# A change to a kernel

A Trainium2 kernel in raw Bass. Each change is traced through the code before it is run; then its result is given, and at the end why.

## The inputs

The reference program's inputs, by name, type and shape:

~~~text
x: float32 [6250, 128]
src: int32 [106250]
dst: int32 [106250]
edge_weight: float32 [106250]
L0_gnn_W1l: float32 [128, 128]
L0_gnn_b1l: float32 [128]
L0_gnn_W1r: float32 [128, 128]
L0_gnn_W2l: float32 [128, 128]
L0_gnn_b2l: float32 [128]
L0_gnn_W2r: float32 [128, 128]
L1_gnn_W_conv: float32 [128, 64]
L1_gnn_b_conv: float32 [64]
L1_gnn_W_lin: float32 [64, 128]
L1_gnn_b_lin: float32 [128]
L2_gnn_W1: float32 [128, 128]
L2_gnn_b1: float32 [128]
L2_gnn_W2: float32 [128, 128]
L2_gnn_b2: float32 [128]
L3_gnn_batch_ptr: int32 [11]
L3_gnn_W: float32 [3, 4, 128, 128]
L3_gnn_bias: float32 [3, 128]
L3_gnn_gamma: float32 [3, 128]
L3_gnn_beta: float32 [3, 128]
~~~

## The kernel

This version passes the check below. Parts that the changes do not touch are left out, as marked.

~~~python
import concourse.bass as bass
from concourse import mybir
from contextlib import ExitStack
F32 = mybir.dt.float32
I32 = mybir.dt.int32
ALU = mybir.AluOpType
ACT = mybir.ActivationFunctionType
P = 128
N, D, E = 6250, 128, 106250
D1 = 64
TILES = -(-N // P)
LAST = N - (TILES - 1) * P
CHUNKS = 832
STEPS = CHUNKS + TILES - 1
CG = 7
FULL = E // P
REST = E - FULL * P
NQ = 16
AHEAD = 32
RING = 64
SUB = 8
BATCH = 4
BODY = 16
GT = 7
GROUPS = TILES // GT
PAD_DST = 1 << 20
EPS = 1e-5
HOPS = 3
LAYERS = 3
LINKS = 16
STAGES = 5
assert RING >= AHEAD + 32 and RING >= NQ + TILES - 1 and STEPS % BODY == 0
assert CHUNKS % RING == 0 and TILES % GT == 0
CHP = 36
STP = 39
MIX = 16
BIAS = 16
QS = 8
RB = 3
HOTS = 27
HB = 3
LEAD, TRAIL = 6, 8
GAP = 4
SLOTS = 6
UNIT = 4
ZQ = 4
STG = 14
FH = 5
assert STP % HB == 0 and HOTS % HB == 0 and 2 * MIX + 4 == CHP and CHP + 3 == STP
KINDS = [0, 1, 2, 3, 4] + ["hop1", "hop2", "hop3"] * LAYERS
def last_step(c):
    return c if c < MIX else 2 * c - MIX + 1 if c < MIX + 3 else c + 3
def step_of(i):
    if i < MIX:
        return i, 0, True
    if i < MIX + 6:
        return MIX + (i - MIX) // 2, (i - MIX) % 2, (i - MIX) % 2 == 0
    return i - 3, 1, True
class Split:
    def __init__(self, sparse, dense, chunk0):
        self.sparse, self.dense = sparse, dense
        self.ns = sum(sparse)
        assert self.ns + sum(dense) == TILES and not any(w % 2 for w in sparse) and set(dense[:-1]) == {4}
        self.pairs = self.ns // 2
        self.batches = self.pairs * STP // HB
        self.mm = sum(dense) * TILES
        self.beats = self.mm // 11
        self.edge0 = chunk0 * P
        self.lane = CHUNKS - chunk0
        self.lap = self.lane // QS
        assert self.lane % QS == 0
        order = [(-(-sum(dense[:k + 1]) * TILES * self.beats // self.mm) - 1, 0, self.ns + 4 * k, w, k)
                 for k, w in enumerate(dense)]
        order += [(self.beat_of(sum(sparse[:q + 1]) // 2 * STP // HB - 1), 1, sum(sparse[:q]), w, q)
                  for q, w in enumerate(sparse)]
        self.order = sorted(order)
        self.ng = len(order)
        self.rank = {(o[1], o[4]): r for r, o in enumerate(self.order)}
        self.turns = [self.order[0][0] + 1]
        for o in self.order[1:]:
            self.turns.append(max(o[0] + 1, self.turns[-1] + GAP))
        self.zeros = 7 * (len(dense) - 1) + -(-TILES // (28 if dense[-1] == 1 else 7))
    def beat_of(self, batch):
        return LEAD + batch * (self.beats - LEAD - TRAIL) // self.batches
    def batches_by(self, beat):
        return sum(self.beat_of(i) <= beat for i in range(self.batches))
    def moved_on(self, r):
        return min(self.batches_by(self.turns[r] + 1), self.batches) + FH
    def group(self, pair):
        q = 0
        while sum(self.sparse[:q + 1]) <= 2 * pair:
            q += 1
        return q
EARLY = Split([4, 4, 2], [4] * 9 + [3], 160)
LATE = Split([4, 4, 4, 4, 2], [4] * 7 + [3], 296)
SPLITS = [EARLY] * 5 + [LATE] * 9
FROM = [SPLITS[max(a - 1, 0)] for a in range(STG)]
GROUP0 = [sum(p.ng for p in SPLITS[:a]) for a in range(STG + 1)]
BATCH0 = [sum(p.batches for p in SPLITS[:a]) for a in range(STG + 1)]
PAIR0 = [sum(p.pairs for p in SPLITS[:a]) for a in range(STG + 1)]
BEAT0 = [sum(p.beats for p in SPLITS[:a]) for a in range(STG + 1)]
UNIT0 = [sum(len(SPLITS[i].dense) * FROM[i].ng for i in range(a)) for a in range(STG + 1)]
DENSE = [(a, k) for a in range(STG) for k in range(len(SPLITS[a].dense))]
SPARSE = [(a, q) for a in range(STG) for q in range(len(SPLITS[a].sparse))]
DENSE_AT = {g: i for i, g in enumerate(DENSE)}
SPARSE_AT = {g: i for i, g in enumerate(SPARSE)}
MOST = max(p.pairs for p in SPLITS)
NS = 2 * MOST
RBLOCKS = -(-MOST // RB)
LAPS = min(EARLY.lap, LATE.lap)
WINDOW = 26
def turning(beat):
    return [(a, r) for a in range(STG) if 0 <= beat - BEAT0[a] < 2 * SPLITS[a].beats
            for r in range(SPLITS[a].ng) if BEAT0[a] + SPLITS[a].turns[r] == beat]
def unit_turn(a, k, u):
    return UNIT0[a] + k * FROM[a].ng + u
def ln_turn(a, r):
    return sum(SPLITS[i].ng for i in (1, 2, 4, 7, 10) if i < a) + (r * 2 if a == STG - 1 else r)
def xo_turn(a, r):
    return sum(SPLITS[i].ng for i in (0, 1, 2, 3, 4, 7, 10) if i < a) + r
ROWS = ["L0_gnn_b1l", "L0_gnn_b2l", "L1_gnn_b_lin", "L2_gnn_b1", "L2_gnn_b2"]
SQUARE = ["L0_gnn_W1l", "L0_gnn_W1r", "L0_gnn_W2l", "L0_gnn_W2r"]
def program(nc, A, out):
    ctx = ExitStack()
    with ctx:
        def sb(name, shape, dt=F32):
            return ctx.enter_context(nc.sbuf_tensor(name, shape, dt))
        def pb(name, shape):
            return ctx.enter_context(nc.psum_tensor(name, shape, F32))
        def sem(name):
            return ctx.enter_context(nc.semaphore(name))
        tables = [nc.dram_tensor(f"table{i}", (TILES * P, D), F32, kind="Internal").ap() for i in range(2)]
        table = tables[0]
        dst_pad = nc.dram_tensor("dst_pad", (CG * P, P), F32, kind="Internal").ap()
        wgt_pad = nc.dram_tensor("wgt_pad", (CG * P, P), F32, kind="Internal").ap()
        src_pad = nc.dram_tensor("src_pad", (CG * P, P), F32, kind="Internal").ap()
        counts = nc.dram_tensor("counts", (len(EARLY.dense) * P, TILES * 512), F32, kind="Internal").ap()
        weights = nc.dram_tensor("weights", (len(LATE.dense) * P, TILES * 512), F32, kind="Internal").ap()
        x_kept = nc.dram_tensor("x_kept", (TILES, P, D), F32, kind="Internal").ap().rearrange("t p d -> p t d")
        xres = sb("xres", [P, TILES, D])
        hcur = sb("hcur", [P, TILES, D])
        outacc = xres
        acc = sb("acc", [P, TILES, D])
        degs = sb("degs", [P, TILES, 2])
        rcnt = sb("rcnt", [P, TILES])
        dinv = sb("dinv", [P, 2, TILES])
        dtmp = sb("dtmp", [P, 2, TILES])
        dmask = sb("dmask", [P, 2, TILES])
        ring_f = sb("ring_f", [P, CHP, D])
        tabs = ring_f[:, :, :].rearrange("p c d -> p (c d)")
        src_idx = tabs[:, 0:CG * P].bitcast(I32)
        dst_rel = tabs[:, CG * P:2 * CG * P]
        wgt = tabs[:, 2 * CG * P:3 * CG * P]
        slot_row = tabs[0:1, 3 * CG * P:4 * CG * P].bitcast(I32)
        tile_row = tabs[0:1, 4 * CG * P:5 * CG * P].bitcast(I32)
        flag = sb("flag", [1, 4])
        flag_i = sb("flag_i", [1, 4], I32)
        first_dst = sb("first_dst", [1, 2], I32)
        same = sb("same", [P, 1])
        lane_idx = [sb("count_idx", [P, EARLY.lane], I32), sb("wgt_idx", [P, LATE.lane], I32)]
        lane_val = [sb("count_val", [P, EARLY.lane]), sb("wgt_val", [P, LATE.lane])]
        f_src = sb("f_src", [P, MOST * CHP], I32)
        f_wgt = sb("f_wgt", [P, MOST * CHP])
        f_dst = sb("f_dst", [P, MOST, STP])
        begun = sb("begun", [P, NS + 1])
        fits = sb("fits", [1, 4, MOST])
        fit = sb("fit", [1, 1])
        spare_i = sb("spare_i", [P, 3], I32)
        spare = sb("spare", [P, 2])
        off_f = sb("off_f", [P, 4, RBLOCKS])
        off_i = sb("off_i", [P, RBLOCKS], I32)
        d2sq = sb("d2sq", [P, TILES])
        room = sb("room", [P, SLOTS, UNIT * 512])
        rflat = room[:, :, :].rearrange("p s n -> p (s n)")
        ring = rflat[:, 0:RING * D].rearrange("p (r d) -> p r d", d=D)
        tb = rflat[:, RING * D:RING * D + GT * D].rearrange("p (t d) -> p t d", d=D)
        t = rflat[:, (RING + GT) * D:(RING + 2 * GT) * D].rearrange("p (t d) -> p t d", d=D)
        stage = sb("stage", [P, RING], I32)
        hot = sb("hot", [P, HOTS, P])
        zz = sb("zz", [P, 4 * GT, D])
        zin = zz[:, 0:2 * GT, :]
        zT = zz[:, 2 * GT:4 * GT, :]
        zflat = zz[:, :, :].rearrange("p t d -> p (t d)")
        z4 = zz[:, 0:4, :]
        zT4 = [zz[:, 4:8, :], zz[:, 8:12, :]]
        hT4 = [zz[:, 12:16, :], zz[:, 16:20, :]]
        t4 = [zz[:, 20:24, :], zz[:, 24:28, :]]
        stats = sb("stats", [P, GT, 6])
        mv = sb("mv", [P, GT, 2])
        sd = sb("sd", [P, GT])
        rstd = sb("rstd", [P, GT])
        w0 = sb("w0", [P, 4, D])
        wc = sb("wc", [P, D1])
        wlin = sb("wlin", [D1, D])
        bc = sb("bc", [D1, 1])
        w2 = sb("w2", [P, 2, D])
        w3 = sb("w3", [P, LAYERS * (HOPS + 1), D])
        rows = sb("rows", [P, len(ROWS), D])
        rows3 = sb("rows3", [P, 3, LAYERS, D])
        ident = sb("ident", [P, P])
        zero_col = sb("zero_col", [P, 1, 1])
        ones = sb("ones", [P, P])
        iota_i = sb("iota_i", [P, P], I32)
        iota = sb("iota", [P, P])
        ci = sb("ci", [P, CG], I32)
        cf = sb("cf", [P, CG])
        number = sb("number", [P, CG])
        chunk_col = sb("chunk_col", [P, CG])
        chunk_idx = sb("chunk_idx", [P, CG], I32)
        base_col = sb("base_col", [P, CG])
        flat = hcur[:, :, :].rearrange("p t d -> p (t d)")
        ge = flat[:, 0:CG * STEPS].rearrange("p (k s) -> p k s", k=CG)
        oflat = acc[:, :, :].rearrange("p t d -> p (t d)")
        step_f = oflat[:, 0:STEPS]
        step_i = oflat[:, 896:896 + STEPS].bitcast(I32)
        chunk_f = oflat[0:1, 1792:1792 + STEPS]
        chunk_i = oflat[0:1, 2688:2688 + STEPS].bitcast(I32)
        tile_f = oflat[0:1, 3584:3584 + STEPS]
        dnat_i = rflat[:, 0:896].bitcast(I32).rearrange("p (k e) -> p k e", k=CG)
        snat_i = rflat[:, 896:1792].bitcast(I32).rearrange("p (k e) -> p k e", k=CG)
        wnat = rflat[:, 1792:2688].rearrange("p (k e) -> p k e", k=CG)
        dnat = rflat[:, 2688:3584].rearrange("p (k e) -> p k e", k=CG)
        snat = rflat[:, 3584:4480].rearrange("p (k e) -> p k e", k=CG)
        dstep = rflat[:, 4480:5376].rearrange("p (k e) -> p k e", k=CG)
        wstep = rflat[:, 5376:6272].rearrange("p (k e) -> p k e", k=CG)
        wraw = rflat[:, 6272:6784].rearrange("p (w d) -> p w d", w=4)
        lanes = [[rflat[:, 6784 + i * EARLY.lane:6784 + i * EARLY.lane + p.lane] for i in range(7)] for p in (EARLY, LATE)]
        below = lanes[0][3][:, 0:3 * P]
        rows_f = oflat[:, 4480:4480 + 3 * RBLOCKS * P].rearrange("p (w k e) -> p w k e", w=3, k=RBLOCKS)
        pstep = [pb(f"pstep{i}", [P, 512]) for i in range(2)]
        pwide = pb("pwide", [P, 3072])
        pT = pwide[:, 0:2048]
        pO = pwide[:, 2048:3072]
        dense_bank = [pwide[:, i * 512:(i + 1) * 512] for i in range(2)]
        t_bank = [pwide[:, 1024 + i * 512:1536 + i * 512] for i in range(2)]
        o_bank = [pwide[:, 2048 + i * 512:2560 + i * 512] for i in range(2)]
        def names(text):
            return [sem(n) for n in text.split()]
        (in_edges, in_x, in_w, g_const, v_nat, pad_out, p_walk, v_walk, walk_dma, v_steps, p_tabs, v_tabs,
         v_chain, a_deg) = names(
            "in_edges in_x in_w g_const v_nat pad_out p_walk v_walk walk_dma v_steps p_tabs v_tabs v_chain a_deg")
        landed = [sem(f"landed{q}") for q in range(NQ)]
# ... lines 243 to 255 left out
        v_begun, off_ready, fast_rows, p_fast, v_x, in_h, fast_go = names(
            "v_begun off_ready fast_rows p_fast v_x in_h fast_go")
        chunk_in = [sem(f"chunk_in{c}") for c in range(CHP)]
        unit_in = [sem(f"unit_in{i}") for i in range(SLOTS)]
        (unit_used, hot_built, batch_done, x_rdy, rows_out, z_done, f_zt_ps, f_zt_done, f_h_ps, f_h_done,
         lin_done, po_done, f_var, f_sd, xo_rdy, fin_rdy, f_chain, f_kept, f_back, f_out) = names(
            "unit_used hot_built batch_done x_rdy rows_out z_done f_zt_ps f_zt_done f_h_ps f_h_done "
            "lin_done po_done f_var f_sd xo_rdy fin_rdy f_chain f_kept f_back f_out")
        pool_go, pe_go, act_go, dve_go, sp_go = names("pool_go pe_go act_go dve_go sp_go")
        DEG = STEPS
# ... lines 266 to 272 left out
            def step(self, a):
                return a * self.steps + (STEP0 + DEG)
            def added(self, a):
                return a * (self.steps + 1) + (ACC0 + DEG + 1)
            def built(self, a):
                return a * (self.steps // BATCH + 2) + (DEG // BATCH + 2)
        def ways(eng, name, fast_of, program_of):
            reg = eng.alloc_register(f"{name}_flag")
            eng.wait_ge(v_flag, 1)
            eng.load([reg], flag_i[0:1, 0:1])
            spread = eng.snap(reg, min_val=0, max_val=1)
            with eng.If(spread > 0):
                fast_of()
            with eng.Else():
                program_of(Way())
        def zero(eng, split, matrix_, zeroed, deep):
            for i in range(split.zeros):
                if i >= deep:
                    eng.wait_ge(zeroed[i % deep], i // deep * 16)
                g, h = divmod(i, 7)
                of = matrix_[min(g, len(split.dense) - 1) * P:(min(g, len(split.dense) - 1) + 1) * P, :]
                if split.dense[-1] > 1 or g < len(split.dense) - 1:
                    eng.dma_start(of[:, h * 3584:(h + 1) * 3584], zflat).then_inc(zeroed[i % deep], 16)
                else:
                    of = of.rearrange("p (b n) -> p b n", n=512)[:, h * 28:min(h * 28 + 28, TILES), 0:P]
                    eng.dma_start(of, zz[:, 0:min(28, TILES - h * 28), :]).then_inc(zeroed[i % deep], 16)
        def wait_zeroed(eng, split, zeroed, deep):
            for q in range(deep):
                eng.wait_ge(zeroed[q], (split.zeros + deep - 1 - q) // deep * 16)
        def x_of(a):
            return hcur if a % 2 == 0 else acc
        def tiles_v(a):
            return tables[a % 2].rearrange("(t p) d -> p t d", p=P)
        def stages(eng, way, stage_of):
            for a in range(STAGES):
                stage_of(way, a, a, None)
            with eng.Fori(0, LAYERS) as layer:
                for k in range(HOPS):
                    stage_of(way, layer * HOPS + (STAGES + k), "hop" + str(k + 1), layer)
        def scale_of(kind):
            return rcnt[:, :] if kind in (0, 1) else dinv[:, 0, :] if kind in (2, 3, 4) else dinv[:, 1, :]
        def uses_h(kind):
            return kind in (0, 1, "hop1")
        block = ctx.enter_context(nc.Block())
        @block.sync
        def _(sp):
# ... lines 319 to 330 left out
            sp.dma_start(dst_pad.rearrange("(k p) e -> p k e", p=P), dnat).then_inc(pad_out, 16)
            sp.dma_start(wgt_pad.rearrange("(k p) e -> p k e", p=P), wnat).then_inc(pad_out, 16)
            sp.dma_start(src_pad.rearrange("(k p) e -> p k e", p=P), snat).then_inc(pad_out, 16)
            for i, p in enumerate((EARLY, LATE)):
                sp.dma_start(first_dst[:, i:i + 1], d[p.edge0:p.edge0 + 1].rearrange("(p e) -> p e", p=1)).then_inc(lanes_in, 16)
            sp.wait_ge(pad_out, 48)
            def lane_load(to, pad, p, by):
                flat_pad = pad.rearrange("c e -> (c e)")
                sp.dma_start(to, flat_pad[p.edge0 + by:p.edge0 + by + p.lane * P].rearrange("(p t) -> p t", p=P)
                             ).then_inc(lanes_in, 16)
            lane_load(lanes[0][0], dst_pad, EARLY, 0)
            lane_load(lanes[0][1], dst_pad, EARLY, LAPS)
            lane_load(lanes[0][2], src_pad, EARLY, 0)
            lane_load(lane_val[1][:, :], wgt_pad, LATE, 0)
            sp.wait_ge(v_x, 1)
            sp.dma_start(hcur[:, 0:TILES - 1, :],
                         A["x"][0:(TILES - 1) * P, :].rearrange("(t p) d -> p t d", p=P)).then_inc(in_h, 16)
            sp.dma_start(hcur[0:LAST, TILES - 1, :], A["x"][(TILES - 1) * P:N, :]).then_inc(in_h, 16)
            def fast():
                sp.wait_ge(lanes_ready, 1)
                lane_load(lanes[1][0], dst_pad, LATE, 0)
                lane_load(lanes[1][2], src_pad, LATE, 0)
                wait_zeroed(sp, EARLY, zeroed_counts, ZQ)
                zero(sp, LATE, weights, zeroed_weights, 1)
                sp.wait_ge(fast_go, 1)
                sp.wait_ge(lanes_ready, 2)
                for a in range(STG):
                    m = weights if a >= STAGES else counts
                    for q in range(QS):
                        if a == 0:
                            sp.wait_ge(scattered[q], EARLY.lap * 16)
                        if a == STAGES:
                            sp.wait_ge(scattered[q], (EARLY.lap + LATE.lap) * 16)
                    for k, w in enumerate(SPLITS[a].dense):
                        of = m[k * P:(k + 1) * P, :].rearrange("p (b n) -> p b n", n=512)
                        for u in range(FROM[a].ng):
                            n = unit_turn(a, k, u)
                            first, nb = FROM[a].order[u][2], FROM[a].order[u][3]
                            if n >= SLOTS:
                                sp.wait_ge(unit_used, n - SLOTS + 1)
                            if a == STG - 1 and k == 0 and u == SLOTS:
                                sp.dma_start(x_of(a + 1)[:, :, :], x_kept).then_inc(f_back, 16)
                            to = room[:, n % SLOTS, 0:nb * w * P].rearrange("p (b n) -> p b n", b=nb)
                            sp.dma_start(to, of[:, first:first + nb, 0:w * P]).then_inc(unit_in[n % SLOTS], 16)
                sp.wait_ge(f_out, (LATE.ng + (LATE.dense[-1] > 1)) * 16)
            def whole(way):
                sp.wait_ge(in_h, 32)
                sp.wait_ge(in_x, 32)
                sp.dma_start(table_v, xres[:, :, :]).then_inc(x_copied, 16)
                def dense(way, a, kind, layer):
                    rows_in = {0: hcur, 1: acc, 2: acc, 3: acc, "hop1": ring, "hop2": ring}.get(kind)
                    with sp.Fori(0, GROUPS) as g:
                        sp.wait_ge(tb_ready, a * GROUPS + g + 1)
                        sp.sem_inc(sp_go, 1)
                        from_ = tb[:, :, :] if rows_in is None else rows_in[:, bass.ds(g * GT, GT), :]
                        sp.dma_start(table_v[:, bass.ds(g * GT, GT), :], from_).then_inc(table_done, 16)
                        if rows_in is None:
                            sp.wait_ge(table_done, (a * GROUPS + g + 1) * 16)
                            sp.sem_inc(tb_free, 1)
                    if rows_in is not None:
                        sp.wait_ge(table_done, (a + 1) * (GROUPS * 16))
                        sp.sem_inc(tb_free, GROUPS)
                    if kind == 4:
                        sp.dma_start(x_kept, hcur[:, :, :]).then_inc(kept, 16)
                stages(sp, way, dense)
                total = STAGES + LAYERS * HOPS
                sp.wait_ge(tb_ready, total * GROUPS)
                for g in range(GROUPS):
                    sl = slice(g * GT, (g + 1) * GT)
                    sp.dma_start(xres[:, sl, :], x_kept[:, sl, :]).then_inc(back[g], 16)
                for g in range(GROUPS):
                    sp.wait_ge(tb_ready, total * GROUPS + g + 1)
                    lo, hi = g * GT, min((g + 1) * GT, TILES - 1)
                    sp.dma_start(out_v[:, lo:hi, :], acc[:, lo:hi, :]).then_inc(out_done, 16)
                sp.dma_start(out[(TILES - 1) * P:N, :], acc[0:LAST, TILES - 1, :]).then_inc(out_done, 16)
                sp.wait_ge(out_done, (GROUPS + 1) * 16)
            ways(sp, "sp", fast, whole)
        @block.gpsimd
        def _(pool):
            pool.iota(iota_i[:, :], pattern=[[1, P]], base=0, channel_multiplier=0).then_inc(g_const, 1)
            pool.iota(ci[:, :], pattern=[[P, CG]], base=0, channel_multiplier=1).then_inc(g_const, 1)
            pool.iota(step_i, pattern=[[1, STEPS]], base=0, channel_multiplier=0).then_inc(g_const, 1)
            pool.memset(ones[:, :], 1.0).then_inc(g_const, 1)
            pool.memset(ident[:, :], 0.0).then_inc(g_const, 1)
            pool.wait_ge(g_const, 5)
            pool.affine_select(out=ident[:, :], in_=ident[:, :], compare_op=ALU.not_equal, fill=1.0, base=0,
                               pattern=[[-1, P]], channel_multiplier=1).then_inc(g_const, 1)
            pool.wait_ge(pad_out, 48)
            pool.wait_ge(v_walk, 1)
            for k in range(CG):
                for rows_, pad in ((dstep, dst_pad), (wstep, wgt_pad)):
                    pool.indirect_dma_start(out=rows_[:, k, :], out_offset=None, in_=pad[:, :],
                                            in_offset=bass.IndirectOffsetOnAxis(ap=chunk_idx[:, k:k + 1], axis=0)
                                            ).then_inc(walk_dma, 16)
            pool.wait_ge(off_ready, 1)
            for k in range(RBLOCKS):
                n = min(RB, MOST - k * RB) * CHP
                for w, pad in enumerate((dst_pad, src_pad, wgt_pad)):
                    runs = pad.rearrange("c (e a) -> (c e) a", a=1)
                    pool.indirect_dma_start(out=rows_f[0:n, w, k, :], out_offset=None, in_=runs[:, :],
                                            in_offset=bass.IndirectOffsetOnAxis(ap=off_i[0:n, k:k + 1], axis=0)
                                            ).then_inc(fast_rows, 16)
            def scatter(which, i):
                m = (counts, weights)[which].rearrange("s (n a) -> (s n) a", a=1)
                r, q = divmod(i, QS)
                done = which * EARLY.lap + r
                if done:
                    pool.wait_ge(scattered[q], done * 16)
                    pool.wait_ge(scattered[(q + 1) % QS], (done + (q == QS - 1)) * 16)
                at = q * (EARLY, LATE)[which].lap + r
                pool.indirect_dma_start(
                    out=m, out_offset=bass.IndirectOffsetOnAxis(ap=lane_idx[which][:, at:at + 1], axis=0),
                    in_=lane_val[which][:, at:at + 1], in_offset=None,
                    compute_op=ALU.add).then_inc(scattered[q], 16)
            def fast():
                pool.wait_ge(lanes_ready, 1)
                wait_zeroed(pool, EARLY, zeroed_counts, ZQ)
                for i in range(EARLY.lane):
                    scatter(0, i)
                wait_zeroed(pool, LATE, zeroed_weights, 1)
                pool.wait_ge(fast_go, 1)
                pool.wait_ge(lanes_ready, 2)
                quota = -(-LATE.lane // STAGES)
                for a, p in enumerate(SPLITS):
                    rows_from = A["x"] if a == 0 else tables[a % 2]
                    if a:
                        pool.wait_ge(rows_out, GROUP0[a] * 16)
                    put = 0
                    for c in range(p.pairs * CHP):
                        pair, slot = divmod(c, CHP)
                        if slot % 4 == 0 and PAIR0[a] + pair > 0:
                            freed = (PAIR0[a] + pair - 1) * STP + last_step(slot + 3)
                            pool.wait_ge(batch_done, freed // HB + 1)
                        pool.indirect_dma_start(out=ring_f[:, slot, :], out_offset=None, in_=rows_from[:, :],
                                                in_offset=bass.IndirectOffsetOnAxis(ap=f_src[:, c:c + 1], axis=0)
                                                ).then_inc(chunk_in[slot], 16)
                        while a < STAGES and put * p.pairs * CHP < (c + 1) * (quota - WINDOW):
                            scatter(1, a * quota + put)
                            put += 1
                    while a < STAGES and put < quota:
                        if a * quota + put < LATE.lane:
                            scatter(1, a * quota + put)
                        put += 1
            def whole(way):
                stages(pool, way, gather)
            def gather(way, a, kind, layer):
                if kind == 0:
                    pool.wait_ge(v_tabs, 1)
                    pool.wait_ge(x_copied, 16)
                else:
                    pool.wait_ge(table_done, a * (GROUPS * 16))
                    pool.sem_inc(pool_go, 1)
                def lap(it, n):
                    for s in range(0, n, SUB):
                        pool.wait_ge(pe_step, way.step(a) + it * RING + (s + SUB - NQ))
                        if s % NQ == 0:
                            pool.wait_ge(idx_staged, a * (way.chunks // NQ) + it * (RING // NQ) + (s // NQ + 1))
                        pool.sem_inc(pool_go, 1)
                        for c in range(s, s + SUB):
                            pool.indirect_dma_start(out=ring[:, c, :], out_offset=None, in_=table[:, :],
                                                    in_offset=bass.IndirectOffsetOnAxis(ap=stage[:, c:c + 1], axis=0)
                                                    ).then_inc(landed[c % NQ], 16)
                laps, rest = divmod(way.chunks, RING)
                with pool.Fori(0, laps) as it:
                    lap(it, RING)
                if rest:
                    lap(laps, rest)
            ways(pool, "pool", fast, whole)
        @block.scalar
        def _(act):
            for i, n in enumerate(SQUARE):
                act.dma_start(wraw[:, i, :], A[n]).then_inc(in_w, 16)
            act.dma_start(wc[:, :], A["L1_gnn_W_conv"]).then_inc(in_w, 16)
            act.dma_start(wlin[:, :], A["L1_gnn_W_lin"]).then_inc(in_w, 16)
            act.dma_start(bc[:, :], A["L1_gnn_b_conv"].rearrange("(n a) -> n a", a=1)).then_inc(in_w, 16)
            act.dma_start(w2[:, 0, :], A["L2_gnn_W1"]).then_inc(in_w, 16)
            act.dma_start(w2[:, 1, :], A["L2_gnn_W2"]).then_inc(in_w, 16)
            act.dma_start(w3[:, :, :], A["L3_gnn_W"].rearrange("l k i o -> i (l k) o")).then_inc(in_w, 16)
            for i, n in enumerate(ROWS):
                act.dma_start(rows[:, i, :], A[n].partition_broadcast(P)).then_inc(in_w, 16)
            for i, n in enumerate(("bias", "gamma", "beta")):
                act.dma_start(rows3[:, i, :, :], A["L3_gnn_" + n].partition_broadcast(P)).then_inc(in_w, 16)
            act.wait_ge(v_nat, 4)
            zero(act, EARLY, counts, zeroed_counts, ZQ)
            act.wait_ge(v_steps, 2)
            act.activation(dtmp[:, :, :], dtmp[:, :, :], ACT.Sqrt).then_inc(a_deg, 1)
            def fast():
                act.wait_ge(fast_go, 1)
                wait_zeroed(act, LATE, zeroed_weights, 1)
                for a in range(STG):
                    for r in range(SPLITS[a].ng):
                        post(a, r)
            def post(a, r):
                kind, G, p = KINDS[a], GROUP0[a] + r, SPLITS[a]
                _, sparse_, first, w, k = p.order[r]
                bank = pstep[SPARSE_AT[a, k] % 2] if sparse_ else dense_bank[DENSE_AT[a, k] % 2]
                cols = slice(first, first + w)
                x_to = x_of(a + 1)
                if sparse_:
                    act.wait_ge(batch_done, BATCH0[a] + sum(p.sparse[:k + 1]) // 2 * STP // HB)
                else:
                    act.wait_ge(unit_used, unit_turn(a, k + 1, 0))
                if kind in ("hop1", "hop2"):
                    for j in range(w):
                        ins = act.activation(x_to[:, first + j, :], bank[:, j * P:(j + 1) * P], ACT.Copy,
                                             scale=d2sq[:, first + j:first + j + 1])
                    ins.then_inc(x_rdy, 1)
                scale = scale_of(kind)
                if r == 0 and a:
                    act.wait_ge(lin_done, G - 1)
                for j in range(w):
                    ins = act.activation(z4[:, j, :], bank[:, j * P:(j + 1) * P], ACT.Copy,
                                         scale=scale[:, first + j:first + j + 1])
                ins.then_inc(z_done, 1)
                if kind in ("hop1", "hop2"):
                    act.wait_ge(x_rdy, G + 1)
                    act.dma_start(tiles_v(a + 1)[:, cols, :], x_to[:, cols, :]).then_inc(rows_out, 16)
                act.wait_ge(f_zt_ps, G + 1)
                if G >= 2:
                    act.wait_ge(lin_done, G - 1)
                ins = act.activation(zT4[G % 2][:, 0:w, :].rearrange("p t d -> p (t d)"), t_bank[0][:, 0:w * P], ACT.Copy)
                if uses_h(kind):
                    ins = act.activation(hT4[G % 2][:, 0:w, :].rearrange("p t d -> p (t d)"), t_bank[1][:, 0:w * P], ACT.Copy)
                ins.then_inc(f_zt_done, 1)
                if kind == 2:
                    act.wait_ge(f_h_ps, r + 1)
                    act.activation(hT4[G % 2][0:D1, 0:w, :].rearrange("p t d -> p (t d)"), t_bank[1][0:D1, 0:w * P],
                                   ACT.Relu, bias=bc[:, :]).then_inc(f_h_done, 1)
                if kind in (1, 2, 4, "hop3"):
                    act.wait_ge(f_var, ln_turn(a, r) + 1)
                    act.activation(sd[:, 0:w], sd[:, 0:w], ACT.Sqrt).then_inc(f_sd, 1)
                if a == STG - 1:
                    act.wait_ge(f_var, ln_turn(a, r) + 2)
                    act.activation(sd[:, 0:w], sd[:, 0:w], ACT.Sqrt).then_inc(f_sd, 1)
                    act.wait_ge(fin_rdy, r + 1)
                    if first + w == TILES:
                        act.dma_start(out[(TILES - 1) * P:N, :], x_to[0:LAST, TILES - 1, :]).then_inc(f_out, 16)
                        cols = slice(first, TILES - 1)
                    if cols.stop > first:
                        act.dma_start(out_v[:, cols, :], x_to[:, cols, :]).then_inc(f_out, 16)
                    return
                if kind in ("hop1", "hop2"):
                    return
                act.wait_ge(xo_rdy, xo_turn(a, r) + 1)
                if kind == 0:
                    ins = act.activation(x_to[:, cols, :], t4[G % 2][:, 0:w, :], ACT.Relu)
                else:
                    after = dinv[:, 1, :] if kind in (4, "hop3") else dinv[:, 0, :]
                    for j in range(w):
                        if kind == 3:
                            ins = act.activation(x_to[:, first + j, :], t4[G % 2][:, j, :], ACT.Relu,
                                                 scale=after[:, first + j:first + j + 1])
                        else:
                            ins = act.activation(x_to[:, first + j, :], xres[:, first + j, :], ACT.Copy,
                                                 scale=after[:, first + j:first + j + 1])
                ins.then_inc(x_rdy, 1)
                if kind == 4:
                    act.dma_start(x_kept[:, cols, :], xres[:, cols, :]).then_inc(f_kept, 16)
                act.wait_ge(x_rdy, G + 1)
                act.dma_start(tiles_v(a + 1)[:, cols, :], x_to[:, cols, :]).then_inc(rows_out, 16)
            def whole(way):
                stages(act, way, dense)
                with act.Fori(0, GROUPS) as g:
                    root(act, g + (3 + LAYERS) * GROUPS)
            def dense(way, a, kind, layer):
                if kind == 0:
                    act.wait_ge(v_tabs, 1)
                    wait_zeroed(act, EARLY, zeroed_counts, ZQ)
                def quarter(a, it, q):
                    act.wait_ge(pe_step, way.step(a) + it * RING + ((q + 1) * NQ - RING))
                    act.sem_inc(act_go, 1)
                    act.activation(stage[:, q * NQ:(q + 1) * NQ], src_idx[:, bass.ds(it * RING + q * NQ, NQ)],
                                   ACT.Copy).then_inc(idx_staged, 1)
                def first_lap(a):
                    for q in range(RING // NQ):
                        quarter(a, 0, q)
# ... lines 607 to 616 left out
                def scaled(g):
                    for j in range(GT):
                        ins = act.activation(zin[:, j, :], acc[:, bass.ds(g * GT + j, 1), :], ACT.Copy,
                                             scale=scale[:, bass.ds(g * GT + j, 1)])
                    if uses_h(kind):
                        ins = act.activation(zin[:, GT:2 * GT, :], (xres if kind == 0 else hcur)[:, bass.ds(g * GT, GT), :],
                                             ACT.Copy)
                    ins.then_inc(z_ready, 1)
                def transposed(g):
                    act.wait_ge(zt_ps, a * GROUPS + g + 1)
                    act.sem_inc(act_go, 1)
                    for lo in range(0, n, 4):
                        hi = min(lo + 4, n)
                        last = act.activation(zT[:, lo:hi, :].rearrange("p t n -> p (t n)"),
                                              pT[:, lo * P:hi * P], ACT.Copy)
                    last.then_inc(zt_ready, 1)
                def hidden(g):
                    if kind == 2:
                        act.wait_ge(h64_ps, g + 1)
                        act.sem_inc(act_go, 1)
                        for lo, hi in ((0, 4), (4, 7)):
                            last = act.activation(zT[0:D1, GT + lo:GT + hi, :].rearrange("p t n -> p (t n)"),
                                                  pT[0:D1, lo * P:hi * P], ACT.Relu, bias=bc[:, :])
                        last.then_inc(h64_ready, 1)
                def norm(g):
                    first = {1: 0, 2: 1, 4: 2}.get(kind)
                    if first is not None:
                        root(act, first * GROUPS + g)
                    if kind == "hop3":
                        root(act, (layer + 3) * GROUPS + g)
# ... lines 647 to 662 left out
            def root(act, n):
                act.wait_ge(var_ready, n + 1)
                act.sem_inc(act_go, 1)
                act.activation(sd[:, :], sd[:, :], ACT.Sqrt).then_inc(sd_ready, 1)
            ways(act, "act", fast, whole)
        @block.tensor
        def _(pe):
# ... lines 670 to 684 left out
            last.then_inc(p_tabs, 1)
            pe.wait_ge(in_w, 16 * (10 + len(ROWS) + 3))
            for i in range(4):
                last = pe.transpose(pstep[0][:, i * P:(i + 1) * P], wraw[:, i, :], ident[:, :])
# ... lines 689 to 704 left out
            for w in range(3):
                for k in range(RBLOCKS):
                    n = min(RB, MOST - k * RB) * CHP
                    last = pe.transpose(pwide[:, w * 512 + k * RB * CHP:w * 512 + k * RB * CHP + n], rows_f[0:n, w, k, :],
                                        ident[0:n, 0:n])
            last.then_inc(p_fast, 1)
# ... lines 711 to 721 left out
            def step(way, a, it, j, gathers):
                if j % BATCH == 0:
                    pe.wait_ge(hot_ready, way.built(a) + it * (BODY // BATCH) + (j // BATCH + 1))
                    pe.wait_ge(acc_done, way.added(a) + it * BODY + (j - (BATCH - 1)))
                if gathers:
                    pe.wait_ge(landed[j % NQ], (a * (way.chunks // NQ) + it + j // NQ + 1) * 16)
                pe.sem_inc(pe_go, 1)
                slot = pe.snap(slots[j], min_val=0, max_val=RING - 1)
                pe.matmul(pstep[j // BATCH % 2][:, j % BATCH * D:(j % BATCH + 1) * D], hot[:, j, :],
                          ring[:, bass.ds(slot, 1), :], start=True, stop=True).then_inc(pe_step, 1)
            def load_slots(it):
                for q in range(0, BODY, 4):
                    pe.load(slots[q:q + 4], slot_row[0:1, bass.ds(it * (BODY) + q, 4)])
            def walk(way, a, gathers, lo, hi):
                with pe.Fori(lo, hi) as it:
                    load_slots(it)
                    for j in range(BODY):
                        step(way, a, it, j, gathers)
            def fast():
                pe.wait_ge(fast_go, 1)
                pe.wait_ge(in_h, 32)
                for a, p in enumerate(SPLITS):
                    batch = 0
                    for b in range(p.beats):
                        for m in range(b * p.mm // p.beats, (b + 1) * p.mm // p.beats):
                            sweep(a, p, m)
                        posts(BEAT0[a] + b)
                        while batch < p.batches and p.beat_of(batch) == b:
                            for n in range(HB):
                                edges(a, p, batch, n)
# ... lines 752 to 754 left out
            def posts(beat):
                for g in turning(beat - 2):
                    if KINDS[g[0]] == 2:
                        mixed(*g)
                for g in turning(beat):
                    turned(*g)
                for g in turning(beat - 1):
                    if KINDS[g[0]] == 2:
                        hidden(*g)
                    else:
                        mixed(*g)
            def sweep(a, p, m):
                k = min(m // (4 * TILES), len(p.dense) - 1)
                w, at = p.dense[k], DENSE_AT[a, k]
                o, j = divmod(m - 4 * TILES * k, w)
                u = 0
                while o >= FROM[a].order[u][3]:
                    o -= FROM[a].order[u][3]
                    u += 1
                first, nb, n = FROM[a].order[u][2], FROM[a].order[u][3], unit_turn(a, k, u)
                bank = dense_bank[at % 2]
                begins, ends = m == 4 * TILES * k, m == 4 * TILES * k + w * TILES - 1
                if begins and at >= 2:
                    b, kb = DENSE[at - 2]
                    pe.wait_ge(z_done, GROUP0[b] + SPLITS[b].rank[0, kb] + 1)
                if o == 0 and j == 0:
                    if k == 0 and a:
                        pe.wait_ge(x_rdy, GROUP0[a - 1] + u + 1)
                    pe.wait_ge(unit_in[n % SLOTS], (n // SLOTS + 1) * 16)
                own = KINDS[a] in (2, 3, 4)
                ins = pe.matmul(bank[:, j * P:(j + 1) * P], room[:, n % SLOTS, (o * w + j) * P:(o * w + j + 1) * P],
                                x_of(a)[:, first + o, :], start=begins, stop=ends and not own)
                if ends and own:
                    for i in range(w):
                        ins = pe.matmul(bank[:, i * P:(i + 1) * P], ident[:, :], x_of(a)[:, p.ns + 4 * k + i, :],
                                        start=False, stop=i == w - 1)
                if o == nb - 1 and j == w - 1:
                    ins.then_inc(unit_used, 1)
            def edges(a, p, batch, n):
                pair, i = divmod(batch * HB + n, STP)
                c, side, fresh = step_of(i)
                q = p.group(pair)
                first, w, at = sum(p.sparse[:q]), p.sparse[q], SPARSE_AT[a, q]
                j = 2 * pair + side - first
                bank = pstep[at % 2]
                begins, ends = 2 * pair == first and i == 0, 2 * pair + 2 == first + w and i == STP - 1
                own = KINDS[a] in (2, 3, 4)
                if n == 0:
                    pe.wait_ge(hot_built, BATCH0[a] + batch + 1)
                if begins and at >= 2:
                    b, qb = SPARSE[at - 2]
                    pe.wait_ge(z_done, GROUP0[b] + SPLITS[b].rank[1, qb] + 1)
                if fresh:
                    pe.wait_ge(chunk_in[c], (PAIR0[a] + pair + 1) * 16)
                ins = pe.matmul(bank[:, j * P:(j + 1) * P], hot[:, ((BATCH0[a] + batch) * HB + n) % HOTS, :],
                                ring_f[:, c, :], start=begins, stop=ends and not own)
                if ends and own:
                    for i in range(w):
                        ins = pe.matmul(bank[:, i * P:(i + 1) * P], ident[:, :], x_of(a)[:, first + i, :],
# ... lines 814 to 816 left out
            def turned(a, r):
                G, first, w = GROUP0[a] + r, SPLITS[a].order[r][2], SPLITS[a].order[r][3]
                pe.wait_ge(z_done, G + 1)
                for j in range(w):
                    ins = pe.transpose(t_bank[0][:, j * P:(j + 1) * P], z4[:, j, :], ident[:, :])
                if uses_h(KINDS[a]):
                    h = xres if KINDS[a] == "hop1" else x_of(a)
                    for j in range(w):
                        ins = pe.transpose(t_bank[1][:, j * P:(j + 1) * P], h[:, first + j, :], ident[:, :])
                ins.then_inc(f_zt_ps, 1)
            def hidden(a, r):
                G, w = GROUP0[a] + r, SPLITS[a].order[r][3]
                pe.wait_ge(f_zt_done, G + 1)
                pe.matmul(t_bank[1][0:D1, 0:w * P], wc[:, :], zT4[G % 2][:, 0:w, :].rearrange("p t d -> p (t d)"),
                          start=True, stop=True).then_inc(f_h_ps, 1)
            def mixed(a, r):
                G, w, kind = GROUP0[a] + r, SPLITS[a].order[r][3], KINDS[a]
                layer = (a - STAGES) // HOPS
                pe.wait_ge(f_zt_done, G + 1)
# ... lines 836 to 854 left out
                ins.then_inc(lin_done, 1)
            def dense(way, a, kind, layer):
                walk(way, a, True, 0, CHUNKS // NQ)
                walk(way, a, False, CHUNKS // NQ, STEPS // NQ)
                n = 2 * GT if uses_h(kind) else GT
                with pe.Fori(0, GROUPS) as g:
# ... lines 861 to 891 left out
                    last.then_inc(o_ps, 1)
            ways(pe, "pe", fast, lambda way: stages(pe, way, dense))
        @block.vector
        def _(dve):
            V = nc.vector
            count = [0]
            def link(ins):
                count[0] += 1
                ins.then_inc(v_chain, 1)
                dve.wait_ge(v_chain, count[0])
# ... lines 902 to 1005 left out
            link(V.tensor_tensor(fits[:, 2, :], fits[:, 2, :], fits[:, 3, :], ALU.mult))
            link(V.tensor_scalar(fits[:, 3, :], fits[:, 1, :], float(CHP * P), None, ALU.is_le))
            link(V.tensor_tensor(fits[:, 2, :], fits[:, 2, :], fits[:, 3, :], ALU.mult))
            link(V.reduce_sum(fit[:, :], fits[:, 2, :], axis=mybir.AxisListType.X))
            link(V.tensor_scalar(off_f[:, 0, 0:1], number[:, 0:1], float(CHP), None, ALU.is_ge))
            link(V.tensor_scalar(off_f[:, 0, 1:2], number[:, 0:1], float(2 * CHP), None, ALU.is_ge))
            link(V.tensor_tensor(off_f[:, 0, 2:3], off_f[:, 0, 0:1], off_f[:, 0, 1:2], ALU.add))
            link(V.tensor_scalar(off_f[:, 0, 2:3], off_f[:, 0, 2:3], float(-CHP), None, ALU.mult))
            link(V.tensor_tensor(off_f[:, 0, 2:3], off_f[:, 0, 2:3], number[:, 0:1], ALU.add))
            link(V.tensor_scalar(off_f[:, 0, 2:3], off_f[:, 0, 2:3], float(P), None, ALU.mult))
# ... lines 1016 to 1052 left out
            dve.wait_ge(p_fast, 1)
            V.tensor_copy(f_src[:, :], pwide[:, 512:512 + MOST * CHP])
            V.tensor_copy(f_wgt[:, :], pwide[:, 1024:1024 + MOST * CHP])
            for p in range(MOST):
                V.tensor_scalar(f_dst[:, p, 0:MIX + 3], pwide[:, p * CHP:p * CHP + MIX + 3], float(2 * p * P), None,
                                ALU.subtract)
                V.tensor_scalar(f_dst[:, p, MIX + 3:STP], pwide[:, p * CHP + MIX:(p + 1) * CHP], float((2 * p + 1) * P), None,
                                ALU.subtract)
            tiles = [dve.alloc_register(f"dve_tile{j}") for j in range(SUB)]
            def build(it, j, weighted):
                i = it * BODY + j
                if weighted:
                    return V.tensor_scalar(hot[:, j % BODY, :], iota[:, :], dst_rel[:, bass.ds(i, 1)],
                                           wgt[:, bass.ds(i, 1)], ALU.is_equal, ALU.mult)
                return V.tensor_scalar(hot[:, j % BODY, :], iota[:, :], dst_rel[:, bass.ds(i, 1)], None, ALU.is_equal)
            def walk_start(weighted):
                for j in range(2 * BATCH):
                    ins = build(0, j, weighted)
                    if j % BATCH == BATCH - 1:
                        ins.then_inc(hot_ready, 1)
# ... lines 1073 to 1107 left out
            def wide(col):
                return col.broadcast_to([P, GT, D])
            def column(x):
                return x.rearrange("p (t a) -> p t a", a=1)
# ... lines 1112 to 1114 left out
            def then(ins):
                fast_count[0] += 1
                ins.then_inc(f_chain, 1)
                dve.wait_ge(f_chain, fast_count[0])
            def fast():
                dve.sem_inc(fast_go, 1)
                dve.wait_ge(lanes_in, 96 + 32)
                place(1)
                for a, p in enumerate(SPLITS):
                    for batch in range(p.batches):
                        n = BATCH0[a] + batch
# ... lines 1126 to 1133 left out
            def due(n):
                for a, p in enumerate(SPLITS):
                    for r in range(p.ng):
                        if BATCH0[a] + p.moved_on(r) == n:
                            post(a, r)
            def one_hot(a, s):
                pair, i = divmod(s, STP)
                c, side, _ = step_of(i)
                col, to = c + 3 * side, hot[:, (BATCH0[a] * HB + s) % HOTS, :]
                if a < STAGES:
                    return V.tensor_scalar(to, iota[:, :], f_dst[:, pair, col:col + 1], None, ALU.is_equal)
                return V.tensor_scalar(to, iota[:, :], f_dst[:, pair, col:col + 1], f_wgt[:, pair * CHP + c:pair * CHP + c + 1],
                                       ALU.is_equal, ALU.mult)
            def post(a, r):
                kind, G = KINDS[a], GROUP0[a] + r
                first, w = SPLITS[a].order[r][2], SPLITS[a].order[r][3]
                layer = (a - STAGES) // HOPS
                sl = slice(first, first + w)
# ... lines 1152 to 1159 left out
                if kind in (0, 3):
# ... lines 1161 to 1163 left out
                    return
                if kind == "hop1" and layer == 0:
                    dve.wait_ge(f_kept, SPLITS[STAGES - 1].ng * 16)
                if kind in ("hop1", "hop2"):
                    V.tensor_tensor(xo, po, xo, ALU.add).then_inc(po_done, 1)
# ... lines 1169 to 1203 left out
            def spread_of(tt, w, turn):
                for j in range(w):
                    ins = V.bn_stats(stats[:, j, :], tt[:, j, :])
                then(ins)
                for j in range(w):
                    ins = V.bn_aggr(mv[:, j, :], stats[:, j, :])
                then(ins)
                V.tensor_scalar(sd[:, 0:w], mv[:, 0:w, 1], EPS, None, ALU.add).then_inc(f_var, 1)
                dve.wait_ge(f_sd, turn + 1)
                then(V.reciprocal(rstd[:, 0:w], sd[:, 0:w]))
            def whole(way):
                stages(dve, way, dense)
                final()
            def dense(way, a, kind, layer):
# ... lines 1218 to 1233 left out
                def tile(g, j):
                    return bass.ds(g * GT + j, 1)
                def tiles_of(g):
                    return bass.ds(g * GT, GT)
                def passed_on(g):
                    for j in range(GT):
                        ins = V.tensor_scalar(ring[:, tile(g, j), :], acc[:, tile(g, j), :], scale[:, tile(g, j)],
                                              after[:, tile(g, j)], ALU.mult, ALU.mult)
                    ins.then_inc(tb_ready, 1)
                def finished(g):
                    G = a * GROUPS + g
                    links = [0]
                    def chained(ins):
                        links[0] += 1
                        ins.then_inc(v_group, 1)
                        dve.wait_ge(v_group, G * LINKS + links[0])
                        dve.sem_inc(dve_go, 1)
# ... lines 1251 to 1318 left out
            def moments(n, chained):
                for j in range(GT):
                    ins = V.bn_stats(stats[:, j, :], t[:, j, :])
                chained(ins)
                for j in range(GT):
                    ins = V.bn_aggr(mv[:, j, :], stats[:, j, :])
                chained(ins)
                chained(V.tensor_scalar(sd[:, :], mv[:, :, 1], EPS, None, ALU.add))
                dve.sem_inc(var_ready, 1)
                dve.wait_ge(sd_ready, n + 1)
                dve.sem_inc(dve_go, 1)
                chained(V.reciprocal(rstd[:, :], sd[:, :]))
            def normalise(n, chained, to):
                moments(n, chained)
                for j in range(GT):
                    ins = V.tensor_scalar(to(j), t[:, j, :], mv[:, j, 0:1], rstd[:, j:j + 1], ALU.subtract, ALU.mult)
                chained(ins)
            def final():
                total = STAGES + LAYERS * HOPS
                for g in range(GROUPS):
                    G = g + total * GROUPS
                    start = [0]
                    def chained(ins):
                        start[0] += 1
                        ins.then_inc(v_group, 1)
                        dve.wait_ge(v_group, G * LINKS + start[0])
# ... lines 1345 to 1351 left out
_INS = ["x", "src", "dst", "edge_weight", "L0_gnn_W1l", "L0_gnn_b1l", "L0_gnn_W1r", "L0_gnn_W2l", "L0_gnn_b2l",
        "L0_gnn_W2r", "L1_gnn_W_conv", "L1_gnn_b_conv", "L1_gnn_W_lin", "L1_gnn_b_lin", "L2_gnn_W1", "L2_gnn_b1",
        "L2_gnn_W2", "L2_gnn_b2", "L3_gnn_W", "L3_gnn_bias", "L3_gnn_gamma", "L3_gnn_beta"]
def kernel(**inputs):
# ... lines 1356 to 1360 left out
    for name in _INS:
        a = np.ascontiguousarray(inputs[name])
        arrays[f"in_{name}"] = a
        A[name] = nc.dram_tensor(f"in_{name}", a.shape, mybir.dt.from_np(a.dtype), kind="ExternalInput").ap()
    out = nc.dram_tensor("out", (N, D), F32, kind="ExternalOutput").ap()
# ... lines 1366 to 1369 left out
~~~

## The check

Each version is built for the chip and then run in the instruction-level simulator with its race detector on. The run must end, and the outputs must be finite and agree with the reference within bounds. A version can fail by a data race, a semaphore race, a deadlock, NaN or inf, wrong values, a read of memory that it has not written, or a refusal by the build. The simulator fills memory that was never written with NaN and refuses most reads of bytes that still belong to an earlier tile. The race detector takes semaphore waits and drains, with what follows from them, as order. Queue order serves between TensorE's matmuls and transposes, except in the row-tile case below; on another engine it does not order a compute instruction's write after an earlier compute instruction's read, whatever the distance. It also counts as data races, when nothing orders them, two engines on one PSUM bank and 32-partition quadrant, reads included; two matmuls from different row tiles of one tiling mode into one bank and quadrant; and two Pool instructions in which different Q7 cores both read or both write the same 16 partitions, the cores being counted from each operand's start partition. A wait on an engine's compute instruction covers its earlier compute instructions. Most reads of SBUF or PSUM bytes last written under another tensor's name are refused, padding included.

## Change 1, to the kernel above

~~~diff
--- before.py
+++ after.py
@@ -109,6 +109,10 @@
 RBLOCKS = -(-MOST // RB)
 LAPS = min(EARLY.lap, LATE.lap)
 WINDOW = 26
+HEAD, CLOSE = 3, 10
+def pace(a, c):
+    units = len(SPLITS[a].dense) * FROM[a].ng
+    return HEAD + c * (units - HEAD - CLOSE) // (SPLITS[a].pairs * CHP)
 def turning(beat):
     return [(a, r) for a in range(STG) if 0 <= beat - BEAT0[a] < 2 * SPLITS[a].beats
             for r in range(SPLITS[a].ng) if BEAT0[a] + SPLITS[a].turns[r] == beat]
@@ -458,9 +462,11 @@
                     put = 0
                     for c in range(p.pairs * CHP):
                         pair, slot = divmod(c, CHP)
-                        if slot % 4 == 0 and PAIR0[a] + pair > 0:
-                            freed = (PAIR0[a] + pair - 1) * STP + last_step(slot + 3)
+                        if PAIR0[a] + pair > 0:
+                            freed = (PAIR0[a] + pair - 1) * STP + last_step(slot)
                             pool.wait_ge(batch_done, freed // HB + 1)
+                        if c % 2 == 0 and c >= 8:
+                            pool.wait_ge(unit_used, UNIT0[a] + pace(a, c))
                         pool.indirect_dma_start(out=ring_f[:, slot, :], out_offset=None, in_=rows_from[:, :],
                                                 in_offset=bass.IndirectOffsetOnAxis(ap=f_src[:, c:c + 1], axis=0)
                                                 ).then_inc(chunk_in[slot], 16)
~~~

### Trace

1. Hunk 1 adds `HEAD, CLOSE = 3, 10` and `pace(a, c)`, which use `SPLITS` and `FROM`, both defined above it. Hunk 2 changes the wait on `batch_done` before each gather into `ring_f[:, slot, :]`: every slot now waits for `last_step(slot)`, where every fourth slot waited for `last_step(slot + 3)`. It also adds a Pool wait on `unit_used` for even c from 8. No buffer, bank or shape changes.

2. Is slot reuse still ordered? Slot 0 of pair 1 in stage 0: freed = 0, so `batch_done` >= 1. Slot 16: last_step = 17, and `step_of(17)` gives (16, 1), its second read. Slot 18: 21, and `step_of(21)` gives (18, 1). Slot 19: 22, which maps to 19. Slot 35: 38, the pair's last step. `freed // HB + 1` counts the batch holding that step, and PAIR0*STP//HB equals BATCH0, since 39 is 13 batches. Slots 0 to 2 of each four wait less than before or the same, but each for its own last reader. The batch_done increment is in left-out lines. The wait formula still addresses the batch of the freed step.

3. `chunk_in[slot]` is one semaphore per slot. PE waits on it at the fresh step, no later than the step just checked, so the slot's next gather cannot increment before that wait has passed. This closes it.

4. Does the new wait have a sound producer? `unit_used` rises only at `ins.then_inc(unit_used, 1)` in `sweep`, once per unit; SP and ACT already wait on it. TensorE matmuls complete in program order, as the Trainium skill's TensorE page states. Nothing clears it in the printed lines, so it is monotone.

5. Can PE need a chunk whose gather waits for a unit PE reaches only later? EARLY: 5 pairs, 65 batches, 1911 matmuls, 173 beats, 13 groups, 10*13 = 130 units. pace = 3 + c*117//180. At beat b PE first runs sweeps up to (b+1)*1911//173, then the edges. Its order has eleven units of 4 tiles, then 2, then 3 (sparse 164, dense 172), so a 4-wide unit takes 16 matmuls.

6. First trips. Batch 2 holds c = 8: beat 8 + 318//65 = 12, 143 matmuls, 8 units; pace is 3 + 5 = 8. Equality, so the wait passes. Batch 3, c = 10: 176 matmuls, 11 units against 9. Batch 4, c = 14: 198, 13 against 12. Batch 5, c = 16: 231, 15 against 13.

7. Middle, where whole units round worst. Batch 28, c = 80: 850 matmuls, 52 + 4 = 56 against 55. Batch 31, c = 88: beat 83, 927 matmuls, 143 past 784, 52 + 8 = 60 against 3 + 57 = 60: equality again. Batch 41, c = 116: 1204, 79 against 78. Batch 43, c = 122: 83 against 82.

8. Late EARLY trips. Batch 55, c = 154: 1579, 104 against 103. Batch 56, c = 158: 106 against 105. Batch 57, c = 160: 108 against 107. Batch 61, c = 170: 1745, 115 against 113. Batch 64, c = 178: 1822, 121 against 118.

9. LATE: 9 pairs, 117 batches, 1519 matmuls, 138 beats, 104 units, pace 3 + c*91//324. FROM is EARLY for stage 5, then LATE; both orders end 2, 3 after eleven fours. Batch 2, c = 8: 121 matmuls, 7 against 5. Batch 54, c = 152: 726, 47 against 45. Batch 106, c = 296: 1331, 87 against 86. Batch 116, c = 322: 1441, 96 against 93. The margin stays positive.

10. Does Pool's slower pace hold another engine in a circle? Pool's scatters follow in its queue. SP waits for the weight scatters only at `a == STAGES`, after issuing all stage 4 units; Pool's last wait in stage 4 is unit 118 of those 130. Stage 5 begins Pool's unit waits only after all scatters are issued. The `rows_out` wait is unchanged. ACT and DVE wait on PE progress, and PE's gathers depend only on units it has already passed, so no circle appears.

11. Do table rewrites stay behind gathers? ACT rewrites the table that a stage gathers from only in the next stage, after the edges of the gathering stage, whose `chunk_in` waits cover every gather. The pacing only delays gathers behind PE progress.

12. Ranking: no fault was found. The riskiest addition is the `unit_used` wait, with zero margin at c = 8 and c = 88 of an EARLY stage; `sweep` running before `edges` in each beat closes it. The omitted edge lines leave a small doubt. A pass is expected.

Verdict before the run: it passes the check (chance of passing: 91 in 100).

### Result

The version deadlocked.

~~~text
DeadlockException: Deadlock detected!
simulate(): machine quiescent with 51 timeline(s) still parked — deadlock:
  core 0 I-233: parked on SemWait { wait: SyncWait { sync_type: semaphore, id: 229, ant_name: Some("unit_used"), wait_mode: sem_ge_imm, wait_value: Some(8), wait_reg: None }, receive_overhead_ns: 0 }
  core 0 I-29072: parked on SemWait { wait: SyncWait { sync_type: semaphore, id: 229, ant_name: Some("unit_used"), wait_mode: sem_ge_imm, wait_value: Some(13), wait_reg: None }, receive_overhead_ns: 8 }
  core 0 I-34081: parked on SemWait { wait: SyncWait { sync_type: semaphore, id: 195, ant_name: Some("chunk_in8"), wait_mode: sem_ge_imm, wait_value: Some(16), wait_reg: None }, receive_overhead_ns: 29 }
[cut]
~~~

## Trying a fix

The message parks `unit_used` >= 8 (I-233, likely SP's wait for unit 13), `unit_used` >= 13 (I-29072, likely ACT's first dense post), and `chunk_in8` >= 16 (I-34081, PE). It is cut; Pool's line is not shown. `LEAD` is 6, so batch 2, which first reads chunk 8, falls on beat 6 + 318//65 = 10. `sweep` has then issued 11*1911//173 = 121 matmuls: seven units of 16. The added Pool wait asks pace(0, 8) = 3 + 5 = 8 before gathering chunk 8, while PE needs that chunk before unit eight. Step 6 of the trace took 8 for `LEAD`. `HEAD` = 3 sets this off. Every pace must stay within PE's sweeps before that chunk; lowering `HEAD` and raising `CLOSE` equally mends all stages at the same slope.

~~~diff
--- before.py
+++ after.py
@@ -110,5 +110,5 @@
 LAPS = min(EARLY.lap, LATE.lap)
 WINDOW = 26
-HEAD, CLOSE = 3, 10
+HEAD, CLOSE = 0, 13
 def pace(a, c):
     units = len(SPLITS[a].dense) * FROM[a].ng
~~~

Slopes stay 117/180 and 91/324. Chunk 8 now asks for 5 of 7 units, chunk 14 for 9 of 11, chunk 88 for 57 of 59, chunk 158 for 102 of 104. Bounding the floors of batch, beat, matmul and unit keeps every EARLY and LATE pace within the sweeps already issued. Slot waits still name each slot's last reader, and no space changes. The remaining risk is a race in left-out lines that the deadlock hid. Chance of passing: 92 in 100.

The patched version passed the check.

The run bears out the forecast: with `HEAD, CLOSE = 0, 13` the deadlock is gone and no race hidden behind it appeared. The patched version was not run on a chip. The patch cures the fault and keeps both waits of hunk 2; it gives up three units of pacing, so Pool may gather that much earlier. `pace` serves both splits, so no other place needs mending. That a smaller cut of `HEAD` would fail is not shown.

## Why change 1 failed

The deciding rule comes from the code: each engine's stream stops at an unmet wait. Before the change, Pool's gathers waited for earlier stages' rows, for scatters and for slots that the previous pair had freed, and not for a sweep of the same beats. A chip would hang likewise (not run); the Trainium skill's page on debugging hangs lists unsatisfiable semaphore waits as a cause.

The trace in hindsight. Step 6 went wrong: "beat 8 + 318//65 = 12, 143 matmuls, 8 units". The 8 is `TRAIL`. Step 5 had asked exactly the right question, and its totals stand, but its "sparse 164" is the same slip: `beat_of(64)` is 6 + 64*159//65 = 162, which leaves the order of units unchanged.

The same two-beat error runs through steps 7 to 9. At c = 14 (batch 4, beat 15) 176 matmuls make 11 units against 12, where step 6 had 13. At c = 88 the beat is 81, with 905 matmuls and 52 + 7 = 59 units against 60, where step 7 had equality. Four more samples that steps 7 and 8 let pass are one unit short as well: c = 80 (54 against 55), c = 122 (81 against 82), c = 158 (104 against 105) and c = 160 (106 against 107).

For LATE, c = 8 has 99 matmuls and 6 units against 5, and c = 296 has 86 against 86, so those samples hold but with less margin than step 9 claims. Its "The margin stays positive" is false: c = 296 has none, and c = 260 (batch 93, beat 104), which it did not sample, has 1155 matmuls and 75 units against 76. The patched version asks for 73 there.

Step 10's "PE's gathers depend only on units it has already passed" and step 12's closure of c = 8 and c = 88 fall with it. The zero margin found there called for a recheck of the constant.

To carry over. When a producer's wait is paced by its consumer's progress, recompute the consumer's count at the first need from the printed constants, and recheck each constant by name wherever the margin comes out zero.
